# Attention block with normalised queries and keys, then top-1 expert feed-forward

A Trainium2 kernel in Tile, and a series of changes to it. Each change is traced through the code, then its result is given.

The kernel normalises two batches of 2048 tokens of width 256, runs attention over normalised queries and keys, and sends each token through one chosen expert. The value `bounded`, computed on the chip from `q_gamma` and `k_gamma`, decides between `bounded_path` and `general_path`, so both are built into the program. In the bounded path the work is cut into Python generators: `between(now)` starts those whose queue time has come and advances each running one to its next `yield`, which fixes the order in which instructions are written. Projection and expert weights arrive raw in `wraw` tiles, are transposed by the tensor engine into PSUM and copied to tiles such as `wvT`. Tiles of one tag share `bufs` slots, a slot is freed when every accessor of its tile is done, and Tile inserts the semaphores that the dependencies need.

## The inputs

The reference program's inputs, by name, type and shape:

~~~text
L0_attn_x: float32 [2, 2048, 256]
L0_attn_ln_gamma: float32 [256]
L0_attn_ln_beta: float32 [256]
L0_attn_q_gamma: float32 [64]
L0_attn_k_gamma: float32 [64]
L0_attn_w_q: float32 [256, 256]
L0_attn_w_k: float32 [256, 256]
L0_attn_w_v: float32 [256, 256]
L0_attn_w_o: float32 [256, 256]
L0_attn_b_o: float32 [256]
L0_ffn_gate_w: float32 [8, 256]
L0_ffn_expert_w: float32 [8, 256, 256]
~~~

## The kernel

This version passes the check below. Parts that the changes do not touch are left out, as marked.

~~~python
from contextlib import ExitStack
import concourse.bass as bass
import concourse.tile as tile
from concourse import mybir
from concourse.masks import make_identity, make_upper_triangular
from concourse._compat import with_exitstack
F32 = mybir.dt.float32
I32 = mybir.dt.int32
U32 = mybir.dt.uint32
AF = mybir.ActivationFunctionType
ALU = mybir.AluOpType
AX = mybir.AxisListType
LN_EPS = 1e-5
RMS_EPS = 1e-8
GAMMA_MAX = 5.0
@with_exitstack
def kernel_body(
    ctx: ExitStack,
    tc: tile.TileContext,
    x: bass.AP,
    ln_gamma: bass.AP,
    ln_beta: bass.AP,
    q_gamma: bass.AP,
    k_gamma: bass.AP,
    w_q: bass.AP,
    w_k: bass.AP,
    w_v: bass.AP,
    w_o: bass.AP,
    b_o: bass.AP,
    gate_w: bass.AP,
    expert_w: bass.AP,
    out: bass.AP,
):
    nc = tc.nc
    P = 128
    B, N, D = x.shape
    E = gate_w.shape[0]
    DH = q_gamma.shape[0]
    H = D // DH
    NCH = D // P
    NT = N // P
    NTT = B * NT
    KB = 512
    NKB = N // KB
    QT4 = KB // P
    XG = 4
    HP = P // DH
    const = ctx.enter_context(tc.tile_pool(name="const", bufs=1))
    store = ctx.enter_context(tc.tile_pool(name="store", bufs=1))
# ... lines 50 to 52 left out
    def load_x(g, pool, tag="xg", bufs=2):
        if pool:
            xs[g] = pool.tile([P, XG, D], F32, tag=tag, name=f"x{g}", bufs=bufs)
        else:
            xs[g] = xs[g - 2]
        nc.sync.dma_start(
            out=xs[g],
            in_=x_f[g * XG * P : (g + 1) * XG * P, :].rearrange("(c p) d -> p c d", p=P),
        )
    def x_tile(t):
        return xs[t // XG][:, t % XG, :]
    gq_all = const.tile([P, DH], F32, tag="gq_all", name="gq_all")
    gk_all = const.tile([P, DH], F32, tag="gk_all", name="gk_all")
    nc.sync.dma_start(out=gq_all, in_=q_gamma.partition_broadcast(P))
    nc.sync.dma_start(out=gk_all, in_=k_gamma.partition_broadcast(P))
    load_x(0, store, "xg0", 1)
    def load_raw(raw, src, name, eng=nc.scalar):
        w = raw.tile([P, NCH, D], F32, tag="wraw", name=name)
        eng.dma_start(out=w, in_=src.rearrange("(c p) i -> p c i", p=P))
        return w
    g_ln = const.tile([P, NCH], F32, tag="g_ln", name="g_ln")
    b_ln = const.tile([P, NCH], F32, tag="b_ln", name="b_ln")
    nc.sync.dma_start(out=g_ln, in_=ln_gamma.rearrange("(c p) -> p c", p=P))
    nc.sync.dma_start(out=b_ln, in_=ln_beta.rearrange("(c p) -> p c", p=P))
    load_x(1, store, "xg1", 1)
    early = ctx.enter_context(ExitStack())
    raw = early.enter_context(tc.tile_pool(name="raw_w", bufs=2))
    wq_raw = load_raw(raw, w_q, "wq_raw")
    wk_raw = load_raw(raw, w_k, "wk_raw")
    ident = const.tile([P, P], F32, tag="ident", name="ident")
    make_identity(nc, ident)
    eps = const.tile([P, 1], F32, tag="eps", name="eps")
    nc.gpsimd.memset(eps, LN_EPS)
    mhalf = const.tile([P, 2 * H], F32, tag="mhalf", name="mhalf")
    nc.gpsimd.memset(mhalf, -0.5)
    ones = const.tile([P, 1], F32, tag="ones", name="ones")
    nc.gpsimd.memset(ones, 1.0)
    eidx = const.tile([P, E], F32, tag="eidx", name="eidx")
    for e in range(E):
        nc.gpsimd.memset(eidx[:, e : e + 1], float(e - E))
    g_q = const.tile([P, 1], F32, tag="g_q", name="g_q")
    g_k = const.tile([P, 1], F32, tag="g_k", name="g_k")
    for r in range(HP):
        nc.gpsimd.dma_start(out=g_q[r * DH : (r + 1) * DH, :], in_=q_gamma.unsqueeze(1))
        nc.gpsimd.dma_start(out=g_k[r * DH : (r + 1) * DH, :], in_=k_gamma.unsqueeze(1))
    bo = const.tile([P, D], F32, tag="bo", name="bo")
    nc.gpsimd.dma_start(out=bo, in_=b_o.partition_broadcast(P))
    gate_raw = const.tile([E, D], F32, tag="gate_raw", name="gate_raw")
    nc.gpsimd.dma_start(out=gate_raw, in_=gate_w)
    gqk = const.tile([P, DH], F32, tag="gqk", name="gqk")
    nc.vector.tensor_tensor(gqk, gq_all, gk_all, ALU.mult)
    gqk2 = const.tile([P, DH], F32, tag="gqk2", name="gqk2")
    nc.vector.tensor_tensor(gqk2, gqk, gqk, ALU.mult)
    gmx2 = const.tile([P, 1], F32, tag="gmx2", name="gmx2")
    nc.vector.tensor_reduce(gmx2, gqk2, AX.X, ALU.max)
    bounded = const.tile([P, 1], I32, tag="bounded", name="bounded")
    nc.vector.tensor_scalar(bounded, gmx2, GAMMA_MAX**2, None, ALU.is_le)
    bound = const.tile([P, 1], F32, tag="bound", name="bound")
    nc.scalar.activation(bound, gmx2, AF.Sqrt, scale=float(DH))
    nbound = const.tile([P, 1], F32, tag="nbound", name="nbound")
    nc.vector.tensor_scalar(nbound, bound, -1.0, None, ALU.mult)
    wqkT = const.tile([P, NCH, 2, D], F32, tag="wqkT", name="wqkT")
    wvT = const.tile([P, NCH, D], F32, tag="wvT", name="wvT")
    woT = const.tile([P, NCH, D], F32, tag="woT", name="woT")
    gateT = const.tile([P, NCH, E], F32, tag="gateT", name="gateT")
    def turn_weight(w, pt, dst):
        for ic in range(NCH):
            for oc in range(NCH):
                nc.tensor.transpose(
                    pt[:, ic * NCH + oc, :], w[:, oc, ic * P : (ic + 1) * P], ident
                )
        nc.vector.tensor_copy(dst, pt.rearrange("p (i o) c -> p i (o c)", i=NCH))
    psum_w = early.enter_context(
        tc.tile_pool(name="psum_w", bufs=2, space=bass.MemoryType.PSUM)
    )
    for i, (w, name) in enumerate(((wq_raw, "pt_wq"), (wk_raw, "pt_wk"))):
        pt = psum_w.tile([P, KB // P, P], F32, tag="ps_w", name=name)
        turn_weight(w, pt, wqkT[:, :, i, :])
    early.close()
    def turn_gate(pt):
        for ic in range(NCH):
            nc.tensor.transpose(
                pt[:, ic, :E], gate_raw[:, ic * P : (ic + 1) * P], ident[:E, :E]
            )
        nc.vector.tensor_copy(gateT, pt[:, :NCH, :E])
    def choose(small, pg, t, pick=None):
        top = small.tile([P, 1], F32, tag="top", name=f"top{t}")
        nc.vector.tensor_reduce(top, pg, AX.X, ALU.max)
        tied = small.tile([P, E], F32, tag="tied", name=f"tied{t}")
        nc.vector.scalar_tensor_tensor(tied, pg, top, eidx, ALU.is_equal, ALU.mult)
        first = small.tile([P, 1], F32, tag="first", name=f"first{t}")
        nc.vector.tensor_reduce(first, tied, AX.X, ALU.min)
        if pick is None:
            pick = small.tile([P, E], F32, tag="pick", name=f"pick{t}")
        nc.vector.tensor_scalar(pick, eidx, first, None, ALU.is_equal)
        return pick
    def bounded_path():
        psum = path.enter_context(
            tc.tile_pool(name="psum_b", bufs=1, space=bass.MemoryType.PSUM)
        )
        raw = path.enter_context(tc.tile_pool(name="raw_b", bufs=2))
        wv_raw = load_raw(raw, w_v, "wv_raw", nc.sync)
        wo_raw = load_raw(raw, w_o, "wo_raw", nc.sync)
        small = path.enter_context(tc.tile_pool(name="small_b", bufs=8))
        kv = path.enter_context(tc.tile_pool(name="kv", bufs=2))
        path.enter_context(
            tc.manual_schedule(
                engines={
# ... lines 161 to 167 left out
        wk = path.enter_context(tc.tile_pool(name="wk", bufs=2))
        route = path.enter_context(tc.tile_pool(name="route", bufs=1))
        dram = path.enter_context(
            tc.tile_pool(name="dram", bufs=1, space=bass.MemoryType.DRAM)
        )
        weTd = dram.tile([E, P, NCH, D], F32, tag="weTd", name="weTd")
        g_q8 = route.tile([P, 1], F32, tag="g_q8", name="g_q8")
        before = route.tile([P, P], F32, tag="before", name="before")
        allones = route.tile([P, P], F32, tag="allones", name="allones")
        col = route.tile([P, P], F32, tag="col", name="col")
        col128 = route.tile([P, NT + E], F32, tag="col128", name="col128")
        token = route.tile([P, NT], F32, tag="token", name="token")
        def four(ps):
            return ps.rearrange("p (a c) -> p a c", c=P)
        def turn_values():
            turn_weight(wv_raw, four(ps_m("pt_wv")), wvT)
            yield
        def turn_rest():
            nc.gpsimd.tensor_scalar(g_q8, g_q, DH**-0.5, None, ALU.mult)
            yield
            turn_weight(wo_raw, four(ps_m("pt_wo")), woT)
            turn_gate(four(ps_m("pt_gate")))
            yield
        def tables():
            make_upper_triangular(nc, before, 1.0, diag=False)
            nc.gpsimd.memset(allones, 1.0)
            for r, step, per_partition in ((col, 1, 0), (col128, P, 0), (token, P, 1)):
                nc.gpsimd.iota(
                    r,
                    [[step, r.shape[-1]]],
                    base=0,
                    channel_multiplier=per_partition,
                    allow_small_or_imprecise_dtypes=True,
                )
            yield
        def ps_m(name):
            return psum.tile([P, KB], F32, tag="ps_m", name=name, bufs=3)
        def ps_s(name):
            return psum.tile([P, HP, KB], F32, tag="ps_s", name=name, bufs=2)
        def rsqrt(dst, src, scale, shift, op):
            n = src.shape[-1]
            t = small.tile([P, 2 * H], F32, tag="rs_t", name="rs_t")
            nc.vector.tensor_scalar(t[:, :n], src, scale, shift, ALU.mult, op)
            nc.gpsimd.tensor_tensor(dst, t[:, :n], mhalf[:, :n], ALU.pow)
        def moments(src, name):
            st = small.tile([P, nc.vector.BN_STATS_DIM], F32, tag="st", name=f"st_{name}")
            nc.vector.bn_stats(st, src)
            mv = small.tile([P, nc.vector.BN_AGGR_DIM], F32, tag="mv", name=f"mv_{name}")
            nc.vector.bn_aggr(mv, st)
            rs = small.tile([P, 1], F32, tag="rs", name=f"rs_{name}")
            return mv, rs
        def norm(src, name, shift=None):
            mv, rs = moments(src, name)
            if shift is None:
                shift = small.tile([P, 1], F32, tag="shift", name=f"shift_{name}")
            if attending:
                rsqrt(rs, mv[:, 1:2], 1.0, LN_EPS, ALU.add)
                nc.gpsimd.tensor_scalar(shift, mv[:, 0:1], rs, -1.0, ALU.mult, ALU.mult)
            else:
                sd = small.tile([P, 1], F32, tag="sd", name=f"sd_{name}")
# ... lines 228 to 231 left out
        class Batch:
            def __init__(self, b):
                self.b = b
                self.QT = [None] * NKB
                self.done = set()
                self.KT = kv.tile([P, NCH, N], F32, tag="KT", name=f"KT{b}")
                self.V = kv.tile([P, NT, D], F32, tag="V", name=f"V{b}")
        def project(bt, t):
# ... lines 240 to 244 left out
            xn = wk.tile([P, D], F32, tag="xn", name=f"xn_{n}")
# ... lines 246 to 252 left out
            xnT = wk.tile([P, NCH, P], F32, tag="xnT", name=f"xnT_{n}")
            for c in range(NCH):
                nc.scalar.activation(
                    xnT[:, c, :],
                    pt[:, c * P : (c + 1) * P],
                    AF.Identity,
                    bias=b_ln[:, c : c + 1],
                    scale=g_ln[:, c : c + 1],
                )
            yield
            pqk = ps_m(f"pqk{n}")
            for c in range(NCH):
                nc.tensor.matmul(
                    pqk,
                    xnT[:, c, :],
                    wqkT[:, c, :, :].rearrange("p a d -> p (a d)"),
                    start=(c == 0),
                    stop=(c == NCH - 1),
                )
            pv = ps_m(f"pv{n}")
            for c in range(NCH):
                nc.tensor.matmul(
                    pv[:, :D],
                    xnT[:, c, :],
                    wvT[:, c, :],
                    start=(c == 0),
                    stop=(c == NCH - 1),
                )
            qk = wk.tile([P, 2 * D], F32, tag="qk", name=f"qk_{n}", bufs=4)
            nc.scalar.copy(qk, pqk)
            nc.scalar.copy(bt.V[:, t, :], pv[:, :D])
            sq = wk.tile([P, 2 * D], F32, tag="sq", name=f"sq_{n}", bufs=1)
            nc.scalar.activation(sq, qk, AF.Square)
            yield
            ss = small.tile([P, 2 * H], F32, tag="ss", name=f"ss_{n}")
# ... lines 288 to 290 left out
            rn = small.tile([P, 2 * H], F32, tag="rn", name=f"rn_{n}")
# ... lines 292 to 305 left out
            if bt.QT[qb] is None:
                bt.QT[qb] = kv.tile([P, NCH, KB], F32, tag="QT", name=f"QT{n}", bufs=NKB + 1)
# ... lines 308 to 312 left out
            if bt.b == 0:
                nc.vector.tensor_scalar(qt, pt3[:, :NCH, :], g_q8, None, ALU.mult)
            else:
                nc.scalar.activation(qt, pt3[:, :NCH, :], AF.Copy, scale=g_q8)
            bt.done.add(t)
            yield
        def expert_weights(e):
            w = load_raw(raw, expert_w[e], f"we_raw{e}")
            yield
            yield
            wt = raw.tile([P, NCH, D], F32, tag="wraw", name=f"weT{e}")
            turn_weight(w, four(ps_m(f"pt_we{e}")), wt)
            nc.sync.dma_start(out=weTd[e], in_=wt)
            yield
# ... lines 327 to 329 left out
        def load_experts():
            nonlocal weD, ring
            ring = kv.tile([P, NT, D], F32, tag="V", name="ring")
            weD = kv.tile([P, NCH, E, D], F32, tag="KT", name="weD")
            for e in range(E):
                nc.sync.dma_start(out=weD[:, :, e, :], in_=weTd[e])
            yield
        class Group:
            def __init__(self, name, n):
                self.name, self.T, self.S, self.met = name, n, n + E - 1, 0
                self.picks = route.tile([P, n, E], F32, tag=f"picks{name}", name=f"picks{name}")
                self.pos = route.tile([P, n], U32, tag=f"pos{name}", name=f"pos{name}")
                self.src = route.tile([P, self.S], U32, tag=f"src{name}", name=f"src{name}")
                self.exp = route.tile([P, self.S], I32, tag=f"exp{name}", name=f"exp{name}")
                self.away = route.tile([P, n], F32, tag=f"away{name}", name=f"away{name}")
                rows = dict(x2=n * P, x2n=n * P, fn=self.S * P)
                for k, v in rows.items():
                    setattr(self, k, dram.tile([v, D], F32, tag=k + name, name=k + name))
        def order(gr):
# ... lines 349 to 355 left out
            def te(name):
                return wk.tile([P, NT, E], F32, tag="te", name=f"{name}{n}", bufs=3)[:, :T, :]
# ... lines 358 to 368 left out
            over = wk.tile([P, E, NT], F32, tag="over", name=f"over{n}", bufs=1)[:, :, :T]
# ... lines 370 to 375 left out
            tiles = small.tile([P, E], F32, tag="tiles", name=f"tiles{n}")
# ... lines 377 to 379 left out
            while k < E:
                more = small.tile([P, E], F32, tag="tiles", name=f"end{k}_{n}")
# ... lines 382 to 385 left out
            start = small.tile([P, E], F32, tag="start", name=f"start{n}")
# ... lines 387 to 394 left out
            pos = small.tile([P, NT], F32, tag="pos", name=f"posf{n}", bufs=1)[:, :T]
# ... lines 396 to 398 left out
            sl = wk.tile([P, NT + E, E - 1], F32, tag="over", name=f"sl{n}", bufs=1)[:, :S, :]
# ... lines 400 to 405 left out
            exp = small.tile([P, NT + E], F32, tag="exp", name=f"expf{n}", bufs=1)[:, :S]
            nc.vector.tensor_reduce(exp, sl, AX.X, ALU.add)
            nc.vector.tensor_copy(gr.exp, exp)
            ge = wk.tile([P, NT, NT + E], F32, tag="ge", name=f"ge{n}", bufs=1)[:, :T, : S + 1]
# ... lines 410 to 415 left out
            tile_1 = small.tile([P, NT], F32, tag="t1", name=f"t1{n}", bufs=1)[:, :T]
            nc.vector.tensor_reduce(tile_1, ge, AX.X, ALU.add)
            row = small.tile([P, NT], F32, tag="row", name=f"row{n}", bufs=1)[:, :T]
            nc.vector.tensor_scalar(row, tile_1, -float(P), float(P), ALU.mult, ALU.add)
            nc.vector.tensor_tensor(row, row, pos, ALU.add)
            ids = wk.tile([P, NT, NT + E], F32, tag="ids", name=f"ids{n}", bufs=1)[:, :T, :S]
# ... lines 422 to 426 left out
            for t in range(0, T, QT4):
                eq = wk.tile([P, 2 * D], F32, tag="qk", name=f"inrow{n}_{t}", bufs=4)
# ... lines 429 to 456 left out
        def places(gr, j):
            n = f"{gr.name}{j}"
            xg = wk.tile([P, D], F32, tag="xgath", name=f"xg{n}", bufs=7)
# ... lines 460 to 476 left out
            w = ring[:, slot * NCH : (slot + 1) * NCH, :]
            nc.sync.dma_start(
                out=w, in_=weTd[bass.ds(e, 1)].rearrange("e p c d -> p (e c) d")
            )
# ... lines 481 to 488 left out
            xT = wk.tile([P, NCH, P], F32, tag="xT", name=f"xT{n}", bufs=5)
# ... lines 490 to 497 left out
            f = wk.tile([P, D], F32, tag="fl", name=f"f{n}", bufs=5)
# ... lines 499 to 501 left out
            fn = wk.tile([P, D], F32, tag="fn", name=f"fn{n}")
            nc.scalar.activation(fn, f, AF.Identity, bias=shift, scale=scale)
            nc.sync.dma_start(out=gr.fn[j * P : (j + 1) * P, :], in_=fn)
            yield
        def collect(gr, t):
            n = f"{gr.name}{t}"
            rows = slice(t * P, (t + 1) * P)
            fn = wk.tile([P, D], F32, tag="fg", name=f"fg{n}")
            nc.gpsimd.indirect_dma_start(
                out=fn,
                out_offset=None,
# ... lines 513 to 517 left out
            x2 = wk.tile([P, D], F32, tag="xr", name=f"x2g{n}")
            nc.sync.dma_start(out=x2, in_=gr.x2[rows, :])
            yield
            yield
            o = wk.tile([P, D], F32, tag="o", name=f"og{n}")
# ... lines 523 to 525 left out
            tt = gr.first + t
            nc.sync.dma_start(out=out_f[tt * P : (tt + 1) * P, :], in_=o)
            yield
        def tokens(bt, qb, j, oTs, rts, gr):
            tt = bt.b * NT + qb * QT4 + j
            pys = ps_s(f"py{tt}")
            for c in range(NCH):
                for r in range(HP):
                    rows = slice(r * DH, (r + 1) * DH)
                    nc.tensor.matmul(
                        pys[:, r, c * D : (c + 1) * D],
                        oTs[c][rows, bass.ts(j, P)],
                        woT[rows, c, :],
                        start=True,
                        stop=True,
                    )
            y = bo
            for c in range(NCH):
                for r in range(HP):
                    z = wk.tile([P, D], F32, tag="y", name=f"y{tt}_{c}_{r}", bufs=3)
# ... lines 546 to 554 left out
            xr = wk.tile([P, D], F32, tag="xr", name=f"xr{tt}")
            nc.sync.dma_start(out=xr, in_=x_f[tt * P : (tt + 1) * P, :])
            if gr:
                away = gr.away[:, tt - gr.first : tt - gr.first + 1]
            else:
                away = small.tile([P, 1], F32, tag="away", name=f"away{tt}")
            scale, _ = norm(y, f"z{tt}", away)
            yield
            x2 = wk.tile([P, D], F32, tag="x2", name=f"x2_{tt}", bufs=4)
# ... lines 564 to 566 left out
            x2n = wk.tile([P, D], F32, tag="x2n", name=f"x2n{tt}", bufs=3)
            nc.scalar.activation(x2n, x2, AF.Identity, bias=shift, scale=scale)
            if gr:
                rows = slice((tt - gr.first) * P, (tt - gr.first + 1) * P)
                nc.sync.dma_start(out=gr.x2[rows, :], in_=x2)
                nc.sync.dma_start(out=gr.x2n[rows, :], in_=x2n)
            yield
            pt = ps_m(f"pt_f{tt}")
# ... lines 575 to 578 left out
            xT = wk.tile([P, NCH, P], F32, tag="xT", name=f"xT{tt}", bufs=5)
# ... lines 580 to 592 left out
            if gr:
                gr.met += 1
                if gr.met == gr.T:
                    queue.append((now, order(gr)))
                    queue.sort(key=lambda q: q[0])
                return
            f = x2n
            EB = KB // D
            for g in range(E // EB):
# ... lines 602 to 610 left out
                for i in range(EB):
                    e = g * EB + i
                    tag = ("f", 2) if e < E - 1 else ("fl", 5)
                    z = wk.tile([P, D], F32, tag=tag[0], name=f"f{tt}_{e}", bufs=tag[1])
                    nc.vector.scalar_tensor_tensor(
# ... lines 616 to 624 left out
            both = small.tile([P, 1], F32, tag="both", name=f"both{tt}")
            nc.gpsimd.tensor_tensor(both, shift, away, ALU.add)
            yield
            o = wk.tile([P, D], F32, tag="o", name=f"o{tt}")
            nc.vector.scalar_tensor_tensor(o, f, scale, x2, ALU.mult, ALU.add)
            nc.vector.tensor_scalar(o, o, both, None, ALU.add)
            nc.sync.dma_start(out=out_f[tt * P : (tt + 1) * P, :], in_=o)
            yield
        queue, running = [], []
        def early(g):
            firsts.add(g)
            return g
        firsts, begun = set(), {}
        def between(now):
            new = []
            while queue and queue[0][0] <= now:
                new.append(queue.pop(0)[1])
                if new[-1] in firsts:
                    next(new[-1])
            old = running[:]
            running.extend(new)
            due = old + [g for g in new if g not in firsts]
            begun.update((g, now) for g in new)
            if now < NT + 4:
                due.sort(key=lambda g: now - begun[g] != 2)
            for g in due:
                if next(g, running) is running:
                    running.remove(g)
        batches = [Batch(b) for b in range(B)]
        for t in range(NT):
            queue.append((t, project(batches[0], t)))
        steps = [
            (b, qb, c, kc)
# ... lines 658 to 663 left out
        for name, first, n in (("A", 0, NT), ("B", NT, NT - QT4)):
            groups.append(Group(name, n))
            groups[-1].first = first
        queue.append((NT + NT * NKB + 4, load_experts()))
        queue.append((2, turn_values()))
        queue.append((3, turn_rest()))
        queue.append((NT + 4, tables()))
        PAIR = 2
        def fetch(g):
            load_x(g, None)
            yield
        def projected(t):
            return NT + 4 + 3 * t
        for t in range(NT):
            queue.append((projected(t), project(batches[1], t)))
        for g in range(2, NTT // XG):
            last = (g - 1) * XG - 1
            queue.append((last + 1 if last < NT else projected(last - NT) + 1, fetch(g)))
        for e in range(E):
            queue.append((NT + 2 * e, expert_weights(e)))
        queue.sort(key=lambda q: q[0])
        def ready(i):
            b, qb, c, kc = steps[i]
            return batches[b].done.issuperset({kc, *range(qb * QT4, (qb + 1) * QT4)})
        def scores(i):
# ... lines 689 to 700 left out
            p = wk.tile([P, HP, KB], F32, tag="p", name=f"p{i}", bufs=5)
# ... lines 702 to 716 left out
        def add(i, p):
            nonlocal acc, first
            kc = steps[i][3]
            if kc == 0:
                first = p
            elif kc == 1:
                acc = wk.tile([P, HP, KB], F32, tag="acc", name=f"acc{i}", bufs=2)
                nc.vector.tensor_tensor(acc, first, p, ALU.add)
            else:
                nc.vector.tensor_tensor(acc, acc, p, ALU.add)
        def weigh(i, p):
            nonlocal po
            b, qb, c, kc = steps[i]
            if kc == 0:
                po = psum.tile([P, KB], F32, tag="ps_o", name=f"po{i}", bufs=1)
# ... lines 732 to 742 left out
        attending = True
        now = lead = 0
        while not all(ready(i) for i in range(PAIR)):
            between(now)
            now += 1
        held = [scores(i) for i in range(PAIR)]
        for g in range(len(steps) // PAIR):
            mine = range(g * PAIR, (g + 1) * PAIR)
            then = [i + PAIR for i in mine if i + PAIR < len(steps)]
            while not all(ready(i) for i in then):
                between(now)
                now += 1
            lead = now - g
            ahead = [scores(i) for i in then]
            for i, p in zip(mine, held):
                add(i, p)
            between(now)
            now += 1
            for i, p in zip(mine, held):
                weigh(i, p)
            held = ahead
            b, qb, c, kc = steps[mine[-1]]
            if kc == NT - 1:
                oT = wk.tile([P, KB], F32, tag="oT", name=f"oT{g}", bufs=4)
                nc.scalar.copy(oT, po)
                rt = small.tile([P, HP * QT4], F32, tag="rt", name=f"rt{g}")
                queue.append((now, block_sums(g, acc, rt)))
                oTs.append(oT)
                rts.append(rt)
                if c == NCH - 1:
                    tt = b * NT + qb * QT4
                    gr = next((g for g in groups if g.first <= tt < g.first + g.T), None)
                    last = gr and tt + QT4 == gr.first + gr.T
                    gap = 2 if last else 4 if then else 1
                    for j in range(QT4):
                        queue.append(
                            (now + 1 + gap * j, tokens(batches[b], qb, j, oTs, rts, gr))
                        )
                    oTs, rts = [], []
                queue.sort(key=lambda q: q[0])
        attending = False
        while queue or running:
            between(now)
            now += 1
    def general_path():
        psum = path.enter_context(
            tc.tile_pool(name="psum_g", bufs=1, space=bass.MemoryType.PSUM)
        )
        raw = path.enter_context(tc.tile_pool(name="raw_g", bufs=2))
        small = path.enter_context(tc.tile_pool(name="small_g", bufs=4))
        gst = path.enter_context(tc.tile_pool(name="gst", bufs=1))
        weT = gst.tile([P, NCH, E, D], F32, tag="weT", name="weT")
# ... lines 795 to 797 left out
        def ps_s(name):
            return psum.tile([P, KB], F32, tag="ps_s", name=name, bufs=5)
        def ps_t(name):
            return psum.tile([P, KB // P, P], F32, tag="ps_t", name=name, bufs=2)
        def ps_o(name):
            return psum.tile([P, DH], F32, tag="ps_o", name=name, bufs=1)
        turn_weight(load_raw(raw, w_v, "wv_raw"), ps_t("pt_wv"), wvT)
        turn_weight(load_raw(raw, w_o, "wo_raw"), ps_t("pt_wo"), woT)
        turn_gate(ps_t("pt_gate"))
        def norm_scalars(src, name):
            st = small.tile([P, nc.vector.BN_STATS_DIM], F32, tag="st", name=f"st_{name}")
            nc.vector.bn_stats(st, src)
            mv = small.tile([P, nc.vector.BN_AGGR_DIM], F32, tag="mv", name=f"mv_{name}")
            nc.vector.bn_aggr(mv, st)
            sd = small.tile([P, 1], F32, tag="sd", name=f"sd_{name}")
            nc.scalar.activation(sd, mv[:, 1:2], AF.Sqrt, bias=eps)
            rs = small.tile([P, 1], F32, tag="rsd", name=f"rsd_{name}")
            nc.vector.reciprocal(rs, sd)
            return mv[:, 0:1], rs
        def layernorm(dst, src, name):
            mean, rs = norm_scalars(src, name)
            nc.vector.tensor_scalar(dst, src, mean, rs, ALU.subtract, ALU.mult)
        ys = [gst.tile([P, D], F32, tag=f"y{t}", name=f"y{t}") for t in range(NTT)]
        with ExitStack() as attn_ctx:
            kv = attn_ctx.enter_context(tc.tile_pool(name="kv", bufs=1))
            wk = attn_ctx.enter_context(tc.tile_pool(name="wk", bufs=2))
            def project(b):
                QT = kv.tile([P, NCH, N], F32, tag="QT", name=f"QT{b}")
                KT = kv.tile([P, NCH, N], F32, tag="KT", name=f"KT{b}")
                V = kv.tile([P, NT, D], F32, tag="V", name=f"V{b}")
                xns, qkns = {}, {}
                def norms(t):
                    n = f"{b}_{t}"
                    x1 = wk.tile([P, D], F32, tag="x1", name=f"x1_{n}")
                    layernorm(x1, x_tile(b * NT + t), f"a{n}")
                    xn = wk.tile([P, D], F32, tag="xn", name=f"xn_{n}")
                    layernorm(xn, x1, f"b{n}")
                    xns[t] = xn
                def products(t):
                    n = f"{b}_{t}"
                    xn = xns.pop(t)
                    pt = ps_t(f"pt_x{n}")
                    for c in range(NCH):
                        nc.tensor.transpose(pt[:, c, :], xn[:, c * P : (c + 1) * P], ident)
                    xnT = wk.tile([P, NCH, P], F32, tag="xnT", name=f"xnT_{n}")
                    for c in range(NCH):
                        nc.scalar.activation(
                            xnT[:, c, :],
                            pt[:, c, :],
                            AF.Identity,
                            bias=b_ln[:, c : c + 1],
                            scale=g_ln[:, c : c + 1],
                        )
                    pqk = ps_s(f"pqk{n}")
                    for c in range(NCH):
                        nc.tensor.matmul(
                            pqk,
                            xnT[:, c, :],
                            wqkT[:, c, :, :].rearrange("p a d -> p (a d)"),
                            start=(c == 0),
                            stop=(c == NCH - 1),
                        )
                    pv = ps_s(f"pv{n}")
                    for c in range(NCH):
                        nc.tensor.matmul(
                            pv[:, :D],
                            xnT[:, c, :],
                            wvT[:, c, :],
                            start=(c == 0),
                            stop=(c == NCH - 1),
                        )
                    nc.scalar.copy(V[:, t, :], pv[:, :D])
                    sq = wk.tile([P, 2 * D], F32, tag="sq", name=f"sq_{n}", bufs=1)
                    nc.scalar.activation(sq, pqk, AF.Square)
                    ss = small.tile([P, 2 * H], F32, tag="ss", name=f"ss_{n}")
# ... lines 873 to 875 left out
                    sc = small.tile([P, 2 * H], F32, tag="sc", name=f"sc_{n}")
# ... lines 877 to 879 left out
                    nr = small.tile([P, 2 * H], F32, tag="nr", name=f"nr_{n}")
                    nc.scalar.activation(nr, sc, AF.Sqrt)
                    rn = small.tile([P, 2 * H], F32, tag="rn", name=f"rn_{n}")
                    nc.vector.reciprocal(rn, nr)
                    qkn = wk.tile([P, 2 * D], F32, tag="qkn", name=f"qkn_{n}")
# ... lines 885 to 891 left out
                def turns(t):
                    n = f"{b}_{t}"
                    qkn = qkns.pop(t)
                    pt = ps_t(f"pt_qk{n}")
                    for c in range(2 * NCH):
                        nc.tensor.transpose(pt[:, c, :], qkn[:, c * P : (c + 1) * P], ident)
# ... lines 898 to 904 left out
                for t in range(NT + 2):
# ... lines 906 to 911 left out
                    if b == 0:
                        if t < E:
                            ew_raw[t] = load_raw(raw, expert_w[t], f"g_we_raw{t}")
                        if 0 < t <= E:
                            turn_weight(
                                ew_raw.pop(t - 1), ps_t(f"pt_we{t - 1}"), weT[:, :, t - 1, :]
                            )
                return QT, KT, V
            def attend(b, QT, KT, V):
                osbs = {}
                def scores(qt, h):
# ... lines 923 to 926 left out
                    mx4 = small.tile([P, NKB], F32, tag="mx4", name=f"mx4_{n}")
                    for c in range(NKB):
                        s = ps_s(f"s{n}_{c}")
                        nc.tensor.matmul(
                            s,
                            QT[rows, hp, bass.ts(qt, P)],
                            KT[rows, hp, bass.ts(c, KB)],
                            start=True,
                            stop=True,
                        )
                        nc.vector.tensor_reduce(mx4[:, c : c + 1], s, AX.X, ALU.max)
                        banks.append(s)
                    nmx = small.tile([P, 1], F32, tag="nmx", name=f"nmx_{n}")
                    nc.vector.tensor_reduce(nmx, mx4, AX.X, ALU.max, negate=True)
                    p = wk.tile([P, N], F32, tag="p", name=f"p_{n}")
                    sum4 = small.tile([P, NKB], F32, tag="sum4", name=f"sum4_{n}")
                    for c in range(NKB):
                        nc.scalar.activation(
                            p[:, bass.ts(c, KB)],
                            banks[c],
                            AF.Exp,
# ... lines 948 to 951 left out
                def values(qt, h, p, sum4):
                    n = f"{b}_{qt}_{h}"
                    G = KB // P
                    pT = wk.tile([P, NT, P], F32, tag="pT", name=f"pT_{n}", bufs=1)
                    po = ps_o(f"po{n}")
                    def weigh(g):
                        for j in range(G):
                            kc = g * G + j
                            nc.tensor.matmul(
                                po,
                                pT[:, kc, :],
                                V[:, kc, h * DH : (h + 1) * DH],
                                start=(kc == 0),
                                stop=(kc == NT - 1),
                            )
                    for g in range(NKB):
                        pt = ps_t(f"pt_p{n}_{g}")
                        for j in range(G):
                            nc.tensor.transpose(pt[:, j, :], p[:, bass.ts(g * G + j, P)], ident)
                        if g % 2 == 0:
                            nc.vector.tensor_copy(pT[:, g * G : (g + 1) * G, :], pt)
                        else:
                            nc.scalar.copy(pT[:, g * G : (g + 1) * G, :], pt)
                        if g > 0:
                            weigh(g - 1)
                    weigh(NKB - 1)
                    tot = small.tile([P, 1], F32, tag="tot", name=f"tot_{n}")
                    nc.vector.tensor_reduce(tot, sum4, AX.X, ALU.add)
                    rt = small.tile([P, 1], F32, tag="rt", name=f"rt_{n}")
                    nc.vector.reciprocal(rt, tot)
                    if h == 0:
                        osbs[qt] = wk.tile([P, D], F32, tag="osb", name=f"osb_{b}_{qt}")
# ... lines 984 to 986 left out
                def project_out(qt):
# ... lines 988 to 992 left out
                    oT = wk.tile([P, NCH, P], F32, tag="oT", name=f"oT_{n}")
# ... lines 994 to 1015 left out
        ffn = path.enter_context(tc.tile_pool(name="ffn", bufs=3))
        x2s, x2ns, banks, picks, fs = {}, {}, {}, {}, {}
        def residual(t):
            zn = ffn.tile([P, D], F32, tag="zn", name=f"zn{t}")
            layernorm(zn, ys[t], f"z{t}")
            x2 = ffn.tile([P, D], F32, tag="x2", name=f"x2_{t}", bufs=5)
            nc.gpsimd.tensor_tensor(x2, x_tile(t), zn, ALU.add)
            x2n = ffn.tile([P, D], F32, tag="x2n", name=f"x2n{t}")
            layernorm(x2n, x2, f"y{t}")
            x2s[t], x2ns[t] = x2, x2n
        def experts(t):
# ... lines 1027 to 1029 left out
            xT = ffn.tile([P, NCH, P], F32, tag="xT", name=f"xT{t}")
# ... lines 1031 to 1037 left out
            EB = KB // D
# ... lines 1039 to 1050 left out
        def combine(t):
            f = x2ns.pop(t)
            pick = picks.pop(t)
            EB = KB // D
            for e in range(E):
                g = ffn.tile([P, D], F32, tag="f", name=f"f{t}_{e}", bufs=4)
# ... lines 1057 to 1067 left out
        def finish(t):
            fn = ffn.tile([P, D], F32, tag="fn", name=f"fn{t}")
            layernorm(fn, fs.pop(t), f"f{t}")
            o = ffn.tile([P, D], F32, tag="o", name=f"o{t}")
            nc.gpsimd.tensor_tensor(o, x2s.pop(t), fn, ALU.add)
            nc.sync.dma_start(out=out_f[t * P : (t + 1) * P, :], in_=o)
# ... lines 1074 to 1087 left out
_INS = [
# ... lines 1089 to 1101 left out
_OUTS = [((2, 2048, 256), "float32")]
def kernel(**inputs):
# ... lines 1104 to 1110 left out
    for name in _INS:
        a = _np.ascontiguousarray(inputs[name])
        arrays[f"in_{name}_dram"] = a
        args.append(nc.dram_tensor(f"in_{name}_dram", a.shape, _mybir.dt.from_np(a.dtype), kind="ExternalInput").ap())
    for i, (shape, dtype) in enumerate(_OUTS):
        dt = _mybir.dt.from_np(_np.dtype(dtype))
        args.append(nc.dram_tensor(f"out_{i}_dram", shape, dt, kind="ExternalOutput").ap())
# ... lines 1118 to 1123 left out
~~~

## The check

Each version is built for the chip and then run in the instruction-level simulator with its race detector on. The run must end, and the outputs must be finite and agree with the reference within bounds. A version can fail by a data race (a PSUM bank conflict among them), a semaphore race, a deadlock, NaN or inf, wrong values, a read of memory that it has not written, or a refusal by the build. The simulator fills memory that was never written with NaN and refuses most reads of bytes that still belong to an earlier tile. Tile gives a tile its slot at its first write; tiles of one tag take their slots in the order in which the code first writes them, while other ready work may be reordered; a deadlock over slots is found when the kernel is built.

## Change 1, to the kernel above

~~~diff
--- before.py
+++ after.py
@@ -90,6 +90,10 @@
     eidx = const.tile([P, E], F32, tag="eidx", name="eidx")
     for e in range(E):
         nc.gpsimd.memset(eidx[:, e : e + 1], float(e - E))
+    g_ln = const.tile([P, NCH], F32, tag="g_ln", name="g_ln")
+    b_ln = const.tile([P, NCH], F32, tag="b_ln", name="b_ln")
+    nc.gpsimd.dma_start(out=g_ln, in_=ln_gamma.rearrange("(c p) -> p c", p=P))
+    nc.gpsimd.dma_start(out=b_ln, in_=ln_beta.rearrange("(c p) -> p c", p=P))
     g_q = const.tile([P, 1], F32, tag="g_q", name="g_q")
     g_k = const.tile([P, 1], F32, tag="g_k", name="g_k")
     for r in range(HP):
~~~

The change allocates `g_ln` and `b_ln` a second time in `const`, under the same tags and names, after the `eidx` memsets, and fills them from `ln_gamma` and `ln_beta` on the `gpsimd` queue. Two things are to be checked: whether the first tiles of tags `g_ln` and `b_ln` give up their single slots before the second are written, and whether every later reader uses tiles holding the loaded values.

The first `g_ln` and `b_ln` are `[P, NCH]` tiles, 2 fp32 values or 8 bytes per partition, in `const` with `bufs=1`. Each has one accessor, its `nc.sync.dma_start`. Between those loads and the new allocation the code loads x and raw weights, builds `ident` and issues memsets, and none of these names either tile. The slot is therefore free once one DMA is done, and that DMA needs nothing from the second tile. The `gpsimd` load is held until then by a completion semaphore, which the Trainium skill, page "DMA: Bandwidth & Descriptors", gives as the means of ordering two DMAs.

The readers printed are the `AF.Identity` activations with `bias=b_ln[:, c : c + 1]` and `scale=g_ln[:, c : c + 1]`, in the bounded `project` and in `products`. Both look the names up in `kernel_body` when called, after the rebinding, so both read the second tiles. Those are filled whole, 256 values each, from the same rearranged sources, and `const` stays open on `ctx`.

Verdict: it passes the check.

Result: the version passed the check.

## Change 2, to the kernel above

~~~diff
--- before.py
+++ after.py
@@ -634,7 +634,7 @@
         def early(g):
             firsts.add(g)
             return g
-        firsts, begun = set(), {}
+        firsts = set()
         def between(now):
             new = []
             while queue and queue[0][0] <= now:
@@ -643,11 +643,7 @@
                     next(new[-1])
             old = running[:]
             running.extend(new)
-            due = old + [g for g in new if g not in firsts]
-            begun.update((g, now) for g in new)
-            if now < NT + 4:
-                due.sort(key=lambda g: now - begun[g] != 2)
-            for g in due:
+            for g in old + [g for g in new if g not in firsts]:
                 if next(g, running) is running:
                     running.remove(g)
         batches = [Batch(b) for b in range(B)]
~~~

The change drops `begun` and the sort of `due` in `between`, so running generators always advance in the order in which they were started. Two things are to be checked: whether tiles of shared tags such as `ps_m`, `xn` and `qk` get their slots in an order that lets every earlier tile be released, and whether `wvT` and `g_q8` are written before `project` reads them.

The sort acted only inside calls of `between` with `now < NT + 4`, which is 20; the call in which each step runs is unchanged. `xn` and `qk` are allocated once per `project`, and project `t` starts in call `t`, so their slots go out in token order. The slot that is needed belongs to an older project, 2 back for `xn` and 4 back for `qk`. With `old` ahead of `new`, the older step comes first, so a release in the same call is written before the request. `pqk` and `pv` leave `ps_m` through `nc.scalar.copy` before the next `yield`, and `turn_weight` empties its bank itself. These slots hold.

`turn_values` writes `wvT` in call 2 and `turn_rest` writes `g_q8` in call 3. The kernel above, which is correct, sorts project 0's third step ahead of `turn_values` in call 2, so the `pv` matmul lies beyond that step, in call 3 or after. `g_q8` is read past a further `yield`, beyond call 3. Both writes come first.

Verdict: it passes the check.

Result: the version passed the check.

## Change 3, to the kernel above

~~~diff
--- before.py
+++ after.py
@@ -66,19 +66,18 @@
     nc.sync.dma_start(out=gq_all, in_=q_gamma.partition_broadcast(P))
     nc.sync.dma_start(out=gk_all, in_=k_gamma.partition_broadcast(P))
     load_x(0, store, "xg0", 1)
+    raw = ctx.enter_context(tc.tile_pool(name="raw_w", bufs=2))
     def load_raw(raw, src, name, eng=nc.scalar):
         w = raw.tile([P, NCH, D], F32, tag="wraw", name=name)
         eng.dma_start(out=w, in_=src.rearrange("(c p) i -> p c i", p=P))
         return w
+    wq_raw = load_raw(raw, w_q, "wq_raw")
+    wk_raw = load_raw(raw, w_k, "wk_raw")
     g_ln = const.tile([P, NCH], F32, tag="g_ln", name="g_ln")
     b_ln = const.tile([P, NCH], F32, tag="b_ln", name="b_ln")
     nc.sync.dma_start(out=g_ln, in_=ln_gamma.rearrange("(c p) -> p c", p=P))
     nc.sync.dma_start(out=b_ln, in_=ln_beta.rearrange("(c p) -> p c", p=P))
     load_x(1, store, "xg1", 1)
-    early = ctx.enter_context(ExitStack())
-    raw = early.enter_context(tc.tile_pool(name="raw_w", bufs=2))
-    wq_raw = load_raw(raw, w_q, "wq_raw")
-    wk_raw = load_raw(raw, w_k, "wk_raw")
     ident = const.tile([P, P], F32, tag="ident", name="ident")
     make_identity(nc, ident)
     eps = const.tile([P, 1], F32, tag="eps", name="eps")
@@ -122,13 +121,13 @@
                     pt[:, ic * NCH + oc, :], w[:, oc, ic * P : (ic + 1) * P], ident
                 )
         nc.vector.tensor_copy(dst, pt.rearrange("p (i o) c -> p i (o c)", i=NCH))
-    psum_w = early.enter_context(
-        tc.tile_pool(name="psum_w", bufs=2, space=bass.MemoryType.PSUM)
-    )
-    for i, (w, name) in enumerate(((wq_raw, "pt_wq"), (wk_raw, "pt_wk"))):
-        pt = psum_w.tile([P, KB // P, P], F32, tag="ps_w", name=name)
-        turn_weight(w, pt, wqkT[:, :, i, :])
-    early.close()
+    with ExitStack() as s:
+        psum_w = s.enter_context(tc.tile_pool(name="psum_w", bufs=2, space=bass.MemoryType.PSUM))
+        for i, (w, name) in enumerate(((wq_raw, "pt_wq"), (wk_raw, "pt_wk"))):
+            pt = psum_w.tile([P, KB // P, P], F32, tag="ps_w", name=name)
+            turn_weight(w, pt, wqkT[:, :, i, :])
+    wv_raw = load_raw(raw, w_v, "wv_raw", nc.sync)
+    wo_raw = load_raw(raw, w_o, "wo_raw", nc.sync)
     def turn_gate(pt):
         for ic in range(NCH):
             nc.tensor.transpose(
@@ -150,9 +149,6 @@
         psum = path.enter_context(
             tc.tile_pool(name="psum_b", bufs=1, space=bass.MemoryType.PSUM)
         )
-        raw = path.enter_context(tc.tile_pool(name="raw_b", bufs=2))
-        wv_raw = load_raw(raw, w_v, "wv_raw", nc.sync)
-        wo_raw = load_raw(raw, w_o, "wo_raw", nc.sync)
         small = path.enter_context(tc.tile_pool(name="small_b", bufs=8))
         kv = path.enter_context(tc.tile_pool(name="kv", bufs=2))
         path.enter_context(
@@ -788,7 +784,6 @@
         psum = path.enter_context(
             tc.tile_pool(name="psum_g", bufs=1, space=bass.MemoryType.PSUM)
         )
-        raw = path.enter_context(tc.tile_pool(name="raw_g", bufs=2))
         small = path.enter_context(tc.tile_pool(name="small_g", bufs=4))
         gst = path.enter_context(tc.tile_pool(name="gst", bufs=1))
         weT = gst.tile([P, NCH, E, D], F32, tag="weT", name="weT")
@@ -801,8 +796,8 @@
             return psum.tile([P, KB // P, P], F32, tag="ps_t", name=name, bufs=2)
         def ps_o(name):
             return psum.tile([P, DH], F32, tag="ps_o", name=name, bufs=1)
-        turn_weight(load_raw(raw, w_v, "wv_raw"), ps_t("pt_wv"), wvT)
-        turn_weight(load_raw(raw, w_o, "wo_raw"), ps_t("pt_wo"), woT)
+        turn_weight(wv_raw, ps_t("pt_wv"), wvT)
+        turn_weight(wo_raw, ps_t("pt_wo"), woT)
         turn_gate(ps_t("pt_gate"))
         def norm_scalars(src, name):
             st = small.tile([P, nc.vector.BN_STATS_DIM], F32, tag="st", name=f"st_{name}")
~~~

The change keeps one `raw_w` pool open for the whole kernel and loads `wv_raw` and `wo_raw` from it once, before the two paths, instead of in a pool per path. Two things are to be checked: whether `wv_raw` and `wo_raw` get the slots of `wq_raw` and `wk_raw` only after those are transposed, and whether `wraw` slots are released in time for the expert weights in either path.

Tag `wraw` has 2 slots in the single `raw_w` pool. `wq_raw` and `wk_raw` take them, and each is read by 4 transposes inside `with ExitStack() as s:`. `wv_raw` and `wo_raw` come next in the code and get those slots when the transposes are done. This place holds.

`wv_raw` now has 8 reads: 4 in `turn_values` and 4 from `turn_weight(wv_raw, ps_t("pt_wv"), wvT)` in `general_path`. `wo_raw` likewise is read in both paths. A slot is freed only when all accessors are done. Since `bounded` is known only on the chip, both paths are in the program, each scheduled as one unit. The lines that call them are left out; the bounded one is taken first here, and the other order is caught the same way at `ew_raw[t] = load_raw(raw, expert_w[t], f"g_we_raw{t}")`.

`expert_weights(0)`, queued at `NT` = 16, needs a `wraw` slot and 0 of 2 are free. The slots wait for the general path's reads; those wait for the bounded block to end; that block contains the waiting load. It sits on `nc.scalar`, ahead of copies that empty `ps_m`, so they stall too. The circle is closed.

Verdict: it deadlocks.

Result: the version deadlocked.

~~~text
DeadlockException: Deadlock detected!
Tile xr2_1848 (needed by I-1849, InstDMACopy from kernel.py::552) is waiting for a slot of tag 'xr' of pool 'wk' (bufs=2); all of that tag's slots are held by xr0_1480, xr1_1647.
Tile we_raw0_873 (needed by I-874, InstDMACopy from kernel.py::72) is waiting for a slot of tag 'wraw' of pool 'raw_w' (bufs=2); all of that tag's slots are held by wo_raw_144, wv_raw_142.
Tile pv0_14_902 (needed by I-903, InstMatmult from kernel.py::270) is waiting for a slot of tag 'ps_m' of pool 'psum_b' (bufs=3); all of that tag's slots are held by pqk0_14_899, pt_qk0_11_885, pt_x0_15_879.
If the tiles on a line above must be live at the same time, raise bufs= for their tag or give some of them another tag.
  line 1113, in kernel: with _tile.TileContext(nc) as tc:
~~~

## Change 4, on top of change 2

~~~diff
--- before.py
+++ after.py
@@ -66,19 +66,18 @@
     nc.sync.dma_start(out=gq_all, in_=q_gamma.partition_broadcast(P))
     nc.sync.dma_start(out=gk_all, in_=k_gamma.partition_broadcast(P))
     load_x(0, store, "xg0", 1)
+    raw = ctx.enter_context(tc.tile_pool(name="raw_w", bufs=2))
     def load_raw(raw, src, name, eng=nc.scalar):
         w = raw.tile([P, NCH, D], F32, tag="wraw", name=name)
         eng.dma_start(out=w, in_=src.rearrange("(c p) i -> p c i", p=P))
         return w
+    wq_raw = load_raw(raw, w_q, "wq_raw")
+    wk_raw = load_raw(raw, w_k, "wk_raw")
     g_ln = const.tile([P, NCH], F32, tag="g_ln", name="g_ln")
     b_ln = const.tile([P, NCH], F32, tag="b_ln", name="b_ln")
     nc.sync.dma_start(out=g_ln, in_=ln_gamma.rearrange("(c p) -> p c", p=P))
     nc.sync.dma_start(out=b_ln, in_=ln_beta.rearrange("(c p) -> p c", p=P))
     load_x(1, store, "xg1", 1)
-    early = ctx.enter_context(ExitStack())
-    raw = early.enter_context(tc.tile_pool(name="raw_w", bufs=2))
-    wq_raw = load_raw(raw, w_q, "wq_raw")
-    wk_raw = load_raw(raw, w_k, "wk_raw")
     ident = const.tile([P, P], F32, tag="ident", name="ident")
     make_identity(nc, ident)
     eps = const.tile([P, 1], F32, tag="eps", name="eps")
@@ -122,13 +121,13 @@
                     pt[:, ic * NCH + oc, :], w[:, oc, ic * P : (ic + 1) * P], ident
                 )
         nc.vector.tensor_copy(dst, pt.rearrange("p (i o) c -> p i (o c)", i=NCH))
-    psum_w = early.enter_context(
-        tc.tile_pool(name="psum_w", bufs=2, space=bass.MemoryType.PSUM)
-    )
-    for i, (w, name) in enumerate(((wq_raw, "pt_wq"), (wk_raw, "pt_wk"))):
-        pt = psum_w.tile([P, KB // P, P], F32, tag="ps_w", name=name)
-        turn_weight(w, pt, wqkT[:, :, i, :])
-    early.close()
+    with ExitStack() as s:
+        psum_w = s.enter_context(tc.tile_pool(name="psum_w", bufs=2, space=bass.MemoryType.PSUM))
+        for i, (w, name) in enumerate(((wq_raw, "pt_wq"), (wk_raw, "pt_wk"))):
+            pt = psum_w.tile([P, KB // P, P], F32, tag="ps_w", name=name)
+            turn_weight(w, pt, wqkT[:, :, i, :])
+    wv_raw = load_raw(raw, w_v, "wv_raw", nc.sync)
+    wo_raw = load_raw(raw, w_o, "wo_raw", nc.sync)
     def turn_gate(pt):
         for ic in range(NCH):
             nc.tensor.transpose(
@@ -150,9 +149,6 @@
         psum = path.enter_context(
             tc.tile_pool(name="psum_b", bufs=1, space=bass.MemoryType.PSUM)
         )
-        raw = path.enter_context(tc.tile_pool(name="raw_b", bufs=2))
-        wv_raw = load_raw(raw, w_v, "wv_raw", nc.sync)
-        wo_raw = load_raw(raw, w_o, "wo_raw", nc.sync)
         small = path.enter_context(tc.tile_pool(name="small_b", bufs=8))
         kv = path.enter_context(tc.tile_pool(name="kv", bufs=2))
         path.enter_context(
@@ -643,7 +639,8 @@
                     next(new[-1])
             old = running[:]
             running.extend(new)
-            for g in old + [g for g in new if g not in firsts]:
+            due = old + [g for g in new if g not in firsts]
+            for g in due[::-1] if now < NT + 4 else due:
                 if next(g, running) is running:
                     running.remove(g)
         batches = [Batch(b) for b in range(B)]
@@ -674,7 +671,7 @@
             queue.append((projected(t), project(batches[1], t)))
         for g in range(2, NTT // XG):
             last = (g - 1) * XG - 1
-            queue.append((last + 1 if last < NT else projected(last - NT) + 1, fetch(g)))
+            queue.append((last + 2 if last < NT else projected(last - NT) + 1, fetch(g)))
         for e in range(E):
             queue.append((NT + 2 * e, expert_weights(e)))
         queue.sort(key=lambda q: q[0])
@@ -784,7 +781,6 @@
         psum = path.enter_context(
             tc.tile_pool(name="psum_g", bufs=1, space=bass.MemoryType.PSUM)
         )
-        raw = path.enter_context(tc.tile_pool(name="raw_g", bufs=2))
         small = path.enter_context(tc.tile_pool(name="small_g", bufs=4))
         gst = path.enter_context(tc.tile_pool(name="gst", bufs=1))
         weT = gst.tile([P, NCH, E, D], F32, tag="weT", name="weT")
@@ -797,8 +793,8 @@
             return psum.tile([P, KB // P, P], F32, tag="ps_t", name=name, bufs=2)
         def ps_o(name):
             return psum.tile([P, DH], F32, tag="ps_o", name=name, bufs=1)
-        turn_weight(load_raw(raw, w_v, "wv_raw"), ps_t("pt_wv"), wvT)
-        turn_weight(load_raw(raw, w_o, "wo_raw"), ps_t("pt_wo"), woT)
+        turn_weight(wv_raw, ps_t("pt_wv"), wvT)
+        turn_weight(wo_raw, ps_t("pt_wo"), woT)
         turn_gate(ps_t("pt_gate"))
         def norm_scalars(src, name):
             st = small.tile([P, nc.vector.BN_STATS_DIM], F32, tag="st", name=f"st_{name}")
~~~

The change shares one `raw_w` pool across both paths, loads `wv_raw` and `wo_raw` before them, runs `due` in reverse while `now < NT + 4`, and queues the earlier fetches one step later. Two things are to be checked: whether each `fetch` follows the last `project` read of the `xs` tile it overwrites, and whether `wv_raw` and `wo_raw` release their `wraw` slots before `expert_weights` needs them.

`fetch(2)` overwrites `xs[0]`, whose last user is project 3. The version it starts from, a correct one, runs that fetch in call 4, after project 3's second step, so project 3's reads of x end there. Now `last + 2` gives call 5, past that step in any order inside a call, and project 8 needs the new rows in call 8. This place holds.

`wraw` has 2 slots in one `raw_w` pool. `wv_raw` and `wo_raw` hold them after `wq_raw` and `wk_raw`. Each is read by 4 transposes in the bounded path, through `turn_values` or `turn_rest`, and by 4 more in `general_path`. Its slot is free after all 8.

Because `bounded` is computed on the chip, both paths are built, each scheduled as a unit. The bounded one is taken first here, as the other order is caught the same way at the expert loads of `general_path`. `expert_weights(0)` in call 16 asks for a slot with 0 free. The slots wait for the general path's transposes, these wait for the bounded block to end, and the block cannot end without this load. Scheduling stops.

Verdict: it deadlocks.

Result: the version deadlocked.

~~~text
DeadlockException: Deadlock detected!
Tile xr2_1848 (needed by I-1849, InstDMACopy from kernel.py::552) is waiting for a slot of tag 'xr' of pool 'wk' (bufs=2); all of that tag's slots are held by xr0_1480, xr1_1647.
Tile we_raw0_839 (needed by I-840, InstDMACopy from kernel.py::72) is waiting for a slot of tag 'wraw' of pool 'raw_w' (bufs=2); all of that tag's slots are held by wo_raw_144, wv_raw_142.
Tile pt_qk0_10_867 (needed by I-868, InstMatmult from kernel.py::297) is waiting for a slot of tag 'ps_m' of pool 'psum_b' (bufs=3); all of that tag's slots are held by pqk0_13_849, pt_x0_14_843, pv0_13_852.
If the tiles on a line above must be live at the same time, raise bufs= for their tag or give some of them another tag.
  line 1110, in kernel: with _tile.TileContext(nc) as tc:
~~~

## Change 5, on top of change 2

This one passes the check and is taken as given; later changes start from it.

~~~diff
--- before.py
+++ after.py
@@ -634,7 +634,7 @@
         def early(g):
             firsts.add(g)
             return g
-        firsts = set()
+        firsts, begun = set(), {}
         def between(now):
             new = []
             while queue and queue[0][0] <= now:
@@ -643,7 +643,8 @@
                     next(new[-1])
             old = running[:]
             running.extend(new)
-            for g in old + [g for g in new if g not in firsts]:
+            due = old + [g for g in new if g not in firsts]
+            for g in due[::-1] if now < NT + 4 else due:
                 if next(g, running) is running:
                     running.remove(g)
         batches = [Batch(b) for b in range(B)]
@@ -674,7 +675,7 @@
             queue.append((projected(t), project(batches[1], t)))
         for g in range(2, NTT // XG):
             last = (g - 1) * XG - 1
-            queue.append((last + 1 if last < NT else projected(last - NT) + 1, fetch(g)))
+            queue.append((last + 2 if last < NT else projected(last - NT) + 1, fetch(g)))
         for e in range(E):
             queue.append((NT + 2 * e, expert_weights(e)))
         queue.sort(key=lambda q: q[0])
~~~

## Change 6, on top of change 5

~~~diff
--- before.py
+++ after.py
@@ -66,19 +66,18 @@
     nc.sync.dma_start(out=gq_all, in_=q_gamma.partition_broadcast(P))
     nc.sync.dma_start(out=gk_all, in_=k_gamma.partition_broadcast(P))
     load_x(0, store, "xg0", 1)
+    raw = ctx.enter_context(tc.tile_pool(name="raw_w", bufs=2))
     def load_raw(raw, src, name, eng=nc.scalar):
         w = raw.tile([P, NCH, D], F32, tag="wraw", name=name)
         eng.dma_start(out=w, in_=src.rearrange("(c p) i -> p c i", p=P))
         return w
+    wq_raw = load_raw(raw, w_q, "wq_raw")
+    wk_raw = load_raw(raw, w_k, "wk_raw")
     g_ln = const.tile([P, NCH], F32, tag="g_ln", name="g_ln")
     b_ln = const.tile([P, NCH], F32, tag="b_ln", name="b_ln")
     nc.sync.dma_start(out=g_ln, in_=ln_gamma.rearrange("(c p) -> p c", p=P))
     nc.sync.dma_start(out=b_ln, in_=ln_beta.rearrange("(c p) -> p c", p=P))
     load_x(1, store, "xg1", 1)
-    early = ctx.enter_context(ExitStack())
-    raw = early.enter_context(tc.tile_pool(name="raw_w", bufs=2))
-    wq_raw = load_raw(raw, w_q, "wq_raw")
-    wk_raw = load_raw(raw, w_k, "wk_raw")
     ident = const.tile([P, P], F32, tag="ident", name="ident")
     make_identity(nc, ident)
     eps = const.tile([P, 1], F32, tag="eps", name="eps")
@@ -122,13 +121,13 @@
                     pt[:, ic * NCH + oc, :], w[:, oc, ic * P : (ic + 1) * P], ident
                 )
         nc.vector.tensor_copy(dst, pt.rearrange("p (i o) c -> p i (o c)", i=NCH))
-    psum_w = early.enter_context(
-        tc.tile_pool(name="psum_w", bufs=2, space=bass.MemoryType.PSUM)
-    )
-    for i, (w, name) in enumerate(((wq_raw, "pt_wq"), (wk_raw, "pt_wk"))):
-        pt = psum_w.tile([P, KB // P, P], F32, tag="ps_w", name=name)
-        turn_weight(w, pt, wqkT[:, :, i, :])
-    early.close()
+    with ExitStack() as s:
+        psum_w = s.enter_context(tc.tile_pool(name="psum_w", bufs=2, space=bass.MemoryType.PSUM))
+        for i, (w, name) in enumerate(((wq_raw, "pt_wq"), (wk_raw, "pt_wk"))):
+            pt = psum_w.tile([P, KB // P, P], F32, tag="ps_w", name=name)
+            turn_weight(w, pt, wqkT[:, :, i, :])
+    wv_raw = load_raw(raw, w_v, "wv_raw", nc.sync)
+    wo_raw = load_raw(raw, w_o, "wo_raw", nc.sync)
     def turn_gate(pt):
         for ic in range(NCH):
             nc.tensor.transpose(
@@ -150,9 +149,6 @@
         psum = path.enter_context(
             tc.tile_pool(name="psum_b", bufs=1, space=bass.MemoryType.PSUM)
         )
-        raw = path.enter_context(tc.tile_pool(name="raw_b", bufs=2))
-        wv_raw = load_raw(raw, w_v, "wv_raw", nc.sync)
-        wo_raw = load_raw(raw, w_o, "wo_raw", nc.sync)
         small = path.enter_context(tc.tile_pool(name="small_b", bufs=8))
         kv = path.enter_context(tc.tile_pool(name="kv", bufs=2))
         path.enter_context(
@@ -634,7 +630,7 @@
         def early(g):
             firsts.add(g)
             return g
-        firsts, begun = set(), {}
+        firsts = set()
         def between(now):
             new = []
             while queue and queue[0][0] <= now:
@@ -662,9 +658,6 @@
             groups.append(Group(name, n))
             groups[-1].first = first
         queue.append((NT + NT * NKB + 4, load_experts()))
-        queue.append((2, turn_values()))
-        queue.append((3, turn_rest()))
-        queue.append((NT + 4, tables()))
         PAIR = 2
         def fetch(g):
             load_x(g, None)
@@ -785,7 +778,6 @@
         psum = path.enter_context(
             tc.tile_pool(name="psum_g", bufs=1, space=bass.MemoryType.PSUM)
         )
-        raw = path.enter_context(tc.tile_pool(name="raw_g", bufs=2))
         small = path.enter_context(tc.tile_pool(name="small_g", bufs=4))
         gst = path.enter_context(tc.tile_pool(name="gst", bufs=1))
         weT = gst.tile([P, NCH, E, D], F32, tag="weT", name="weT")
@@ -798,8 +790,8 @@
             return psum.tile([P, KB // P, P], F32, tag="ps_t", name=name, bufs=2)
         def ps_o(name):
             return psum.tile([P, DH], F32, tag="ps_o", name=name, bufs=1)
-        turn_weight(load_raw(raw, w_v, "wv_raw"), ps_t("pt_wv"), wvT)
-        turn_weight(load_raw(raw, w_o, "wo_raw"), ps_t("pt_wo"), woT)
+        turn_weight(wv_raw, ps_t("pt_wv"), wvT)
+        turn_weight(wo_raw, ps_t("pt_wo"), woT)
         turn_gate(ps_t("pt_gate"))
         def norm_scalars(src, name):
             st = small.tile([P, nc.vector.BN_STATS_DIM], F32, tag="st", name=f"st_{name}")
~~~

The change shares one `raw_w` pool across both paths, loads `wv_raw` and `wo_raw` before them, and removes `begun` and the queue entries for `turn_values`, `turn_rest` and `tables`. Two things are to be checked: whether the `wraw` slots are released before `expert_weights` needs them, and whether `wvT`, `woT`, `gateT`, `g_q8` and the `route` tables are written before the bounded path reads them.

`wraw` has 2 slots in the one `raw_w` pool. `wq_raw` and `wk_raw` pass them on to `wv_raw` and `wo_raw`. With `turn_values` and `turn_rest` no longer queued, the bounded path reads neither; the 4 transposes of each stand in `general_path`, and a slot is freed only after them. `bounded` is computed on the chip, so both paths are built, each scheduled as a unit, the bounded one first, as `we_raw0`, a tile of the bounded path, shows in the messages for changes 3 and 4.

`expert_weights(0)`, queued at `NT` = 16, needs a third `wraw` slot and finds 0 free. The slots wait for the general path's transposes, those wait for the bounded block to end, and the block holds the waiting load. The circle is closed.

The second place holds a further fault. In the bounded path only the removed generators wrote `wvT`, `woT`, `gateT`, `g_q8` and tables such as `before`, yet `project` still reads `wvT` and `g_q8`. The deadlock is met first: slots are dealt out while the program is being scheduled, so no finished program exists in which `project` could read the unwritten `wvT`.

Verdict: it deadlocks.

Result: the version deadlocked.

~~~text
DeadlockException: Deadlock detected!
Tile xr2_1823 (needed by I-1824, InstDMACopy from kernel.py::552) is waiting for a slot of tag 'xr' of pool 'wk' (bufs=2); all of that tag's slots are held by xr0_1455, xr1_1622.
Tile we_raw0_822 (needed by I-823, InstDMACopy from kernel.py::72) is waiting for a slot of tag 'wraw' of pool 'raw_w' (bufs=2); all of that tag's slots are held by wo_raw_144, wv_raw_142.
Tile pt_qk0_10_850 (needed by I-851, InstMatmult from kernel.py::297) is waiting for a slot of tag 'ps_m' of pool 'psum_b' (bufs=3); all of that tag's slots are held by pqk0_13_832, pt_x0_14_826, pv0_13_835.
If the tiles on a line above must be live at the same time, raise bufs= for their tag or give some of them another tag.
  line 1107, in kernel: with _tile.TileContext(nc) as tc:
~~~
